# A change to a kernel

A Trainium2 kernel in raw Bass. Each change is traced through the code before it is run; then its result is given, and at the end why.

## The inputs

The reference program's inputs, by name, type and shape:

~~~text
L0_attn_x: float32 [1, 2048, 256]
L0_attn_w_qkv: float32 [256, 768]
L0_attn_w_o: float32 [256, 256]
L0_ffn_ln_w: float32 [256]
L0_ffn_ff_ln_w: float32 [256]
L0_ffn_wq: float32 [256, 2048]
L0_ffn_wk: float32 [256, 512]
L0_ffn_wv: float32 [256, 512]
L0_ffn_wo: float32 [2048, 256]
L0_ffn_gate_w: float32 [256, 8]
L0_ffn_w1: float32 [8, 256, 896]
L0_ffn_w3: float32 [8, 256, 896]
L0_ffn_w2: float32 [8, 896, 256]
~~~

## The kernel

This version passes the check below. Parts that the changes do not touch are left out, as marked.

~~~python
from contextlib import ExitStack
import concourse.bass as bass
import numpy as np
from concourse import mybir
F32 = mybir.dt.float32
F32R = mybir.dt.float32r
BF16 = mybir.dt.bfloat16
ALU = mybir.AluOpType
ACT = mybir.ActivationFunctionType
AX = mybir.AxisListType
P = 128
T = 2048
D = 256
DK = D // P
NT = T // P
CH = 512
NC = T // CH
TPC = CH // P
EPS = 1e-5
NEG = -1e38
HA, HDA = 16, 16
SCALE_A = 1.0 / float(np.sqrt(HDA))
HPT = P // HDA
UA = 2 * D // P
HB, KVB, HDB = 16, 4, 128
SCALE_B = 1.0 / float(np.sqrt(HDB))
REP = HB // KVB
# ... lines 28 to 32 left out
def wait_apart(eng, sem, value, passed):
    eng.wait_ge(sem, value + 1)
    eng.sem_inc(passed, 1)
class Chain:
    def __init__(self, eng, sem, passed, base=0):
        self.eng, self.sem, self.passed, self.base, self.n = eng, sem, passed, base, 0
    def link(self, ins):
        ins.then_inc(self.sem, 1)
        self.n += 1
        wait_apart(self.eng, self.sem, self.base + self.n, self.passed)
class Core:
    def __init__(self, nc, root):
# ... lines 45 to 53 stand in the diff
        self.closed = []
    def keep(self, name, shape, dt=F32):
        return self.root.enter_context(self.nc.sbuf_tensor(name, shape, dt))
    def scratch(self, name, shape, dt=F32):
        return self.nc.dram_tensor(name, shape, dt, kind="Internal").ap()
def phase_sbuf(nc, stack):
    def sb(name, shape, dt=F32):
        return stack.enter_context(nc.sbuf_tensor(name, shape, dt))
    return sb
def raw(ap):
    return ap.bitcast(F32)
def three_products(nc, out, w_hi, w_lo, x_hi, x_lo, first, last):
    nc.tensor.matmul(out, w_hi, x_hi, start=first, stop=False, skip_group_check=True)
    nc.tensor.matmul(out, w_lo, x_hi, start=False, stop=False, skip_group_check=True)
    return nc.tensor.matmul(out, w_hi, x_lo, start=False, stop=last, skip_group_check=True)
def root(core, act, out, var, asked, asked_at, answered):
    act.wait_ge(asked, asked_at + 1)
    core.nc.scalar.activation(out, var, ACT.Sqrt, bias=core.eps[:]).then_inc(answered, 1)
def layer_norm_stats(nc, chain, core, src, answered, answer):
    for t in range(TPC):
        last = nc.vector.bn_stats(core.stats[:, t, :], src(t))
    chain.link(last)
    for t in range(TPC):
        last = nc.vector.bn_aggr(core.mv[:, t, :], core.stats[:, t, :])
# ... lines 78 to 82 left out
        last = nc.vector.bn_stats(core.stats[:, t, :], src(t))
    chain.link(last)
    for t in range(TPC):
        last = nc.vector.bn_aggr(core.mv[:, t, :], core.stats[:, t, :])
# ... lines 87 to 91 left out
def phase_norm(core, tag, mode, hT, gate=None, load=None):
# ... lines 93 to 95 left out
    with ExitStack() as st:
# ... lines 97 to 111 left out
        with nc.Block() as block:
# ... lines 113 to 121 left out
            def _(dve):
# ... lines 123 to 126 left out
                with dve.Fori(0, NC) as c:
                    chain = Chain(dve, chained, core.passed, c * CHAIN)
                    src = core.R if mode == "rms" else core.X
# ... lines 130 to 214 left out
        ps = st.enter_context(nc.psum_tensor("ps_pa", [P, 2, 2, CH], F32))
# ... lines 216 to 219 left out
        stored = [core.sem(f"pa_stored{i}") for i in range(2)]
# ... lines 221 to 294 left out
def phase_attention_a(core, V_all, O_all):
    nc = core.nc
    SR = 4 * HDA
    VW = 32
    NB = 3
# ... lines 300 to 317 left out
        ps = st.enter_context(nc.psum_tensor("ps_aa", [P, 2, 2, CH], F32))
        pm = st.enter_context(nc.psum_tensor("pm_aa", [P, 2, CH], F32))
        po = st.enter_context(nc.psum_tensor("po_aa", [P, CH], F32))
        pt = st.enter_context(nc.psum_tensor("pt_aa", [P, CH], F32))
# ... lines 322 to 327 left out
        scored, exped, valued = core.sem("aa_scored"), core.sem("aa_exped"), core.sem("aa_valued")
        o_copied, o_T, o_summed, o_done = core.sem("aa_o_copied"), core.sem("aa_o_T"), core.sem("aa_o_summed"), core.sem("aa_o_done")
        chained = core.sem("aa_chained")
        def steps(eng, step, peel=0):
# ... lines 332 to 510 left out
                    def finish(i):
                        th = t[0]
                        dve.wait_ge(o_T, th * NC + i + 2)
                        wait(dve, o_done, th * NC + i)
                        src = pt[:, :].rearrange("p (t g v) -> p t v g", t=TPC, v=VW)[:, :, 0:HDA + 1, :]
                        nc.vector.tensor_reduce(osum[:], src, axis=AX.X, op=ALU.add).then_inc(o_summed, 1)
                        dve.wait_ge(o_summed, th * NC + i + 2)
                        nc.vector.reciprocal(orec[:], osum[:, :, HDA:HDA + 1]).then_inc(chained, 1)
                        dve.wait_ge(chained, th * NC + i + 2)
                        nc.vector.tensor_tensor(O_all[:, i * TPC:(i + 1) * TPC, bass.ds(th * HDA, HDA)],
                                                osum[:, :, 0:HDA], orec[:].broadcast_to([P, TPC, HDA]),
                                                ALU.mult).then_inc(o_done, 1)
# ... lines 523 to 543 left out
def phase_output_a(core, O_all, woa_in):
    nc = core.nc
    with ExitStack() as st:
# ... lines 547 to 556 left out
        pt = st.enter_context(nc.psum_tensor("pt_oa", [P, 2, CH], F32))
        py = st.enter_context(nc.psum_tensor("py_oa", [P, 2, CH], F32))
        w_loaded, w_high, w_split = core.sem("oa_w_loaded"), core.sem("oa_w_high"), core.sem("oa_w_split")
        turned, hi_done, lo_done = core.sem("oa_turned"), core.sem("oa_hi"), core.sem("oa_lo")
        y_done, y_out, chained = core.sem("oa_y_done"), core.sem("oa_y_out"), core.sem("oa_chained")
        rooted = core.sem("oa_rooted")
        with nc.Block() as block:
# ... lines 564 to 605 left out
            def _(dve):
# ... lines 607 to 609 left out
                def low(t):
                    dve.wait_ge(hi_done, t + 2)
                    nc.vector.tensor_tensor(ot_lo[:, t % 2, :, :],
                                            pt[:, t % 2, 0:D].rearrange("p (k t) -> p k t", k=DK),
                                            ot_hi[:, t % 2, :, :], ALU.subtract).then_inc(lo_done, 1)
                low(0)
                for t in range(NT):
                    if t + 1 < NT:
                        low(t + 1)
# ... lines 619 to 624 left out
                    ins = nc.vector.tensor_scalar(yn[:], y, mv[:, 0:1], rs[:], ALU.subtract, ALU.mult)
                    ins.then_inc(y_out, 1)
                    dve.wait_ge(y_out, t + 2)
                    chain.link(nc.vector.tensor_tensor(core.X[:, t, :], core.X[:, t, :], yn[:], ALU.add))
def phase_project_b(core, hT, wq_in, wkv_in, cos_in, sin_in):
    nc = core.nc
    hT_hi, hT_lo = hT
# ... lines 632 to 637 stand in the diff
        w_hi = sb("wb_hi", [P, DK, NWC], F32R)
        w_lo = sb("wb_lo", [P, DK, NWC], F32R)
        cos = sb("cos_b", [P, T])
        sin = sb("sin_b", [P, T])
        sw = sb("sw_b", [P, 2, CH])
# ... lines 643 to 645 left out
        v_hi = sb("v_hi_b", [P, 2, KVB * HDB], F32R)
        v_lo = sb("v_lo_b", [P, 2, KVB * HDB], F32R)
        ps = st.enter_context(nc.psum_tensor("ps_pb", [P, 4, CH], F32))
# ... lines 649 to 653 left out
        stored = [core.sem(f"pb_stored{i}") for i in range(2)]
        v_done, v_high, v_low = core.sem("pb_v_done"), core.sem("pb_v_high"), core.sem("pb_v_low")
        v_stored = [core.sem(f"pb_v_stored{i}") for i in range(2)]
        WT = NWC // CH
        pieces = [(dk, w) for dk in range(DK) for w in range(WT)]
        with nc.Block() as block:
            @block.sync
            def _(sp):
# ... lines 662 to 665 left out
                    if n >= 2:
                        sp.wait_ge(w_low, n)
                    sp.dma_start(w_raw[:, n % 2, :, :], wq_in[:, dk, w * 4:(w + 1) * 4, :]).then_inc(loaded[n % 2], 16)
                with sp.Fori(0, NC) as c:
                    for h in range(NH):
# ... lines 671 to 684 stand in the diff
                with pe.Fori(0, NC) as c:
                    for h in range(NH):
                        if h >= 4:
                            pe.wait_ge(cos_done, c * NH + h - 3 + 1)
                            pe.wait_ge(swapped, c * NH + h - 3 + 1)
                        else:
                            pe.wait_ge(cos_done, c * NH + 1)
                            pe.wait_ge(swapped, c * NH + 1)
                        for dk in range(DK):
                            last = three_products(
                                nc, ps[:, h % 4, :], w_hi[:, dk, h * P:(h + 1) * P], w_lo[:, dk, h * P:(h + 1) * P],
                                hT_hi[:, dk, bass.ds(c * CH, CH)], hT_lo[:, dk, bass.ds(c * CH, CH)],
                                dk == 0, dk == DK - 1)
                        last.then_inc(projected, 1)
                pe.wait_ge(cos_done, NC * NH + 1)
                pe.wait_ge(swapped, NC * NH + 1)
# ... lines 701 to 710 left out
            def _(act):
                for n, (dk, w) in enumerate(pieces):
                    act.wait_ge(loaded[n % 2], (n // 2 + 1) * 16 + 1)
                    nc.scalar.activation(w_hi[:, dk, w * CH:(w + 1) * CH],
                                         w_raw[:, n % 2, :, :].rearrange("p a b -> p (a b)"), ACT.Copy).then_inc(w_high, 1)
                with act.Fori(0, NC) as c:
                    for h in range(NH):
                        act.wait_ge(projected, c * NH + h + 2)
                        if h >= 2:
                            act.wait_ge(sin_done, c * NH + h)
                        else:
                            act.wait_ge(sin_done, c * NH + 1)
                        nc.scalar.activation(sw[0:HALF, h % 2, :], ps[HALF:P, h % 4, :], ACT.Copy)
                        nc.scalar.activation(sw[HALF:P, h % 2, :], ps[0:HALF, h % 4, :], ACT.Copy).then_inc(swapped, 1)
# ... lines 725 to 731 stand in the diff
                pool.wait_ge(tab_loaded, 33)
                with pool.Fori(0, NC) as c:
                    for h in range(NH):
                        if h >= 2:
                            pool.wait_ge(r_done, c * NH + h)
                        else:
                            pool.wait_ge(r_done, c * NH + 1)
                        wait_apart(pool, swapped, c * NH + h + 1, core.passed)
                        nc.gpsimd.tensor_tensor(ts[:, h % 2, :], sw[:, h % 2, :], sin[:, bass.ds(c * CH, CH)],
                                                ALU.mult).then_inc(sin_done, 1)
            @block.vector
            def _(dve):
                for n, (dk, w) in enumerate(pieces):
                    dve.wait_ge(w_high, n + 2)
                    nc.vector.tensor_tensor(w_lo[:, dk, w * CH:(w + 1) * CH],
                                            w_raw[:, n % 2, :, :].rearrange("p a b -> p (a b)"),
                                            w_hi[:, dk, w * CH:(w + 1) * CH], ALU.subtract).then_inc(w_low, 1)
                dve.wait_ge(tab_loaded, 33)
                with dve.Fori(0, NC) as c:
                    def cosine(h):
                        dve.wait_ge(swapped, c * NH + h + 2)
                        nc.vector.tensor_tensor(tc[:, h % 2, :], ps[:, h % 4, :], cos[:, bass.ds(c * CH, CH)],
                                                ALU.mult).then_inc(cos_done, 1)
                    dve.wait_ge(r_done, c * NH + 1)
                    cosine(0)
                    for h in range(NH):
                        if h + 1 < NH:
                            dve.wait_ge(r_done, c * NH + h + 1)
# ... lines 760 to 775 stand in the diff
    nc = core.nc
    LEAD = 3
    slots = [TPC * (i + 1) + 1 for i in range(NC)]
    slot0 = [sum(slots[:i]) for i in range(NC)]
    SLOTS = sum(slots)
    tiles0 = [TPC * sum(j + 1 for j in range(i)) for i in range(NC)]
    TILES = TPC * sum(j + 1 for j in range(NC))
    parts = [1, 1, 2, 2]
    part0 = [TPC * sum(parts[:i]) for i in range(NC)]
    PARTS = TPC * sum(parts)
    with ExitStack() as st:
        sb = phase_sbuf(nc, st)
        k_raw = sb("k_raw", [P, T])
        k_hi = sb("k_hi", [P, T], F32R)
        k_lo = sb("k_lo", [P, T], F32R)
        v_hi = sb("v_hi", [P, NT, HDB], F32R)
        v_lo = sb("v_lo", [P, NT, HDB], F32R)
        q_raw = sb("q_raw", [P, 2, CH])
        q_hi = sb("q_hi", [P, 2, CH], F32R)
        q_lo = sb("q_lo", [P, 2, CH], F32R)
        p = sb("p_b", [P, 2, TPC, T])
        pT_hi = sb("pT_hi", [P, 3, CH], F32R)
        pT_lo = sb("pT_lo", [P, 3, CH], F32R)
        mx = sb("mx_b", [P, 4, 2])
        bias = sb("bias_b", [P, 2, TPC])
        rsum = sb("rsum_b", [P, 2, TPC])
        rrec = sb("rrec_b", [P, TPC])
        diag = sb("diag_b", [P, TPC, P])
        r_sb = sb("r_sb_b", [P, CH])
        o_sb = sb("o_sb_b", [P, 2, CH])
# ... lines 806 to 812 stand in the diff
        turned, high, low, valued = (core.sem(f"ab_{n}") for n in ("turned", "high", "low", "valued"))
        inverted, diagonal, spread, spread_out = (core.sem(f"ab_{n}") for n in ("inverted", "diagonal", "spread", "spread_out"))
# ... lines 815 to 821 stand in the diff
            turned_to = 0
            for r in range(TPC):
# ... lines 824 to 830 stand in the diff
                    if turned_to < tiles:
# ... lines 832 to 903 stand in the diff
                            pe.wait_ge(exped, h * NT + (i + 1) * TPC + 1)
                        if n < 3:
                            pe.wait_ge(spread_out, h * NC + 1)
                        elif kt < 3:
                            pe.wait_ge(spread_out, h * NC + i + 1)
                        g = max(0, kt - i * TPC)
                        for r in range(g, TPC):
                            last = nc.tensor.transpose(pt[:, n % 3, r * P:(r + 1) * P],
                                                       p[:, i % 2, r, kt * P:(kt + 1) * P], core.ident[:])
# ... lines 913 to 927 stand in the diff
                        pe.wait_ge(diagonal, h * NC + i + 2)
# ... lines 929 to 981 stand in the diff
                        act.wait_ge(o_ready, h * NC + i + 1)
                        nc.scalar.activation(r_sb[:], pt[:, (slot0[i] + TPC * (i + 1)) % 3, :],
                                             ACT.Copy).then_inc(spread_out, 1)
                    def store(i):
# ... lines 986 to 1067 stand in the diff
        sb = phase_sbuf(nc, st)
        wo = sb("wob", [P, HB, D])
        wo_hi = sb("wob_hi", [P, HB, D], F32R)
        wo_lo = sb("wob_lo", [P, HB, D], F32R)
        o_raw = [sb(f"o_raw{i}", [P, HB, P]) for i in range(2)]
        o_hi = [sb(f"o_hi{i}", [P, HB, P], F32R) for i in range(2)]
        o_lo = [sb(f"o_lo{i}", [P, HB, P], F32R) for i in range(2)]
        py = st.enter_context(nc.psum_tensor("py_ob", [P, 2, CH], F32))
# ... lines 1076 to 1078 left out
        with nc.Block() as block:
            @block.sync
            def _(sp):
                core.open_semaphores(sp)
                sp.dma_start(wo[:], wob_in).then_inc(w_loaded, 16)
                with sp.Fori(0, NT // 2) as j:
                    for i in range(2):
                        sp.wait_ge(lo_done, (2 * j + i - 1 if i == 1 else 2 * j) + 1)
                        sp.dma_start(o_raw[i][:], core.o_b[:, :, bass.ds((2 * j + i) * P, P)]).then_inc(loaded[i], 16)
# ... lines 1088 to 1120 left out
def phase_experts(core, hT, gates, w13_in, w2_in):
# ... lines 1122 to 1124 left out
    with ExitStack() as st:
# ... lines 1126 to 1137 left out
        py = st.enter_context(nc.psum_tensor("py_e", [P, 4, CH], F32))
        loaded, high, low = core.sem("e_loaded"), core.sem("e_w_high"), core.sem("e_w_low")
# ... lines 1140 to 1218 left out
def phase_route(core, gates, tri_in):
    nc = core.nc
    with ExitStack() as st:
# ... lines 1222 to 1229 left out
        loaded, chained, shifted, exped = (core.sem(f"rt_{n}") for n in ("loaded", "chained", "shifted", "exped"))
# ... lines 1231 to 1263 left out
def phase_final(core, out):
    nc = core.nc
    with ExitStack() as st:
        sb = phase_sbuf(nc, st)
        yn = sb("yn_f", [P, TPC, D])
        rooted, stored, chained = core.sem("f_rooted"), core.sem("f_stored"), core.sem("f_chained")
        with nc.Block() as block:
# ... lines 1271 to 1275 left out
            def _(dve):
                for c in range(NC):
                    chain = Chain(dve, chained, core.passed, 5 * c)
                    layer_norm_stats(nc, chain, core, lambda t: core.R[:, c * TPC + t, :], rooted, c + 1)
                    for t in range(TPC):
                        last = nc.vector.tensor_scalar(yn[:, t, :], core.R[:, c * TPC + t, :], core.mv[:, t, 0:1],
                                                       core.rstd[:, t, :], ALU.subtract, ALU.mult)
                    chain.link(last)
                    Xc = core.X[:, c * TPC:(c + 1) * TPC, :]
                    ins = nc.vector.tensor_tensor(Xc, Xc, yn[:], ALU.add)
                    chain.link(ins)
            @block.sync
            def _(sp):
                core.open_semaphores(sp)
                for c in range(NC):
                    sp.wait_ge(chained, 5 * (c + 1) + 1)
                    sp.dma_start(out[:, c * TPC:(c + 1) * TPC, :], core.X[:, c * TPC:(c + 1) * TPC, :]).then_inc(stored, 16)
                sp.wait_ge(stored, NC * 16 + 1)
def program(nc, x, ident, identb, maskq, maskt, wcol, cos_a, sin_a, cos_b, sin_b, wa, woa, wqkv, wob,
            gate, tri, w13, w2, out, stop=99, dbg=None):
# ... lines 1296 to 1304 stand in the diff
        core.ident = core.keep("ident", [P, P])
        core.identb = core.keep("identb", [P, P], BF16)
        core.ones = core.keep("ones", [P, P])
        core.eps = core.keep("eps", [P, 1])
        core.maskq = core.keep("maskq", [P, P], BF16)
        core.maskt = core.keep("maskt", [P, 3 * P + CH], BF16)
        core.wcol = core.keep("wcol", [P, 3, DK])
        core.stats = core.keep("stats", [P, TPC, 6])
        core.mv = core.keep("mv", [P, TPC, 2])
        core.rstd = core.keep("rstd", [P, TPC, 1])
        core.logits = core.keep("logits", [P, NT, NE])
        gates = core.keep("gates", [P, NT, NE])
        gate_w = core.keep("gate_w", [P, DK, NE])
        def load(sp, loaded):
            for dst, src in ((core.X, x), (core.ident, ident), (core.identb, identb), (core.maskq, maskq),
                             (core.maskt, maskt), (core.wcol, wcol), (gate_w, gate)):
                sp.dma_start(dst[:], src).then_inc(loaded, 16)
# ... lines 1322 to 1347 left out
def shape_constants():
    f = np.float32
    pos = np.arange(T, dtype=f)
    half = HDA // 2
# ... lines 1352 to 1361 left out
    maskq = np.where(i[None, :] > i[:, None], NEG, 0.0).astype(bf)
# ... lines 1363 to 1366 left out
    return dict(ident=np.eye(P, dtype=f), identb=np.eye(P, dtype=f).astype(bf), maskq=maskq, maskt=maskt,
                cos_a=cos_a, sin_a=sin_a, cos_b=cos_b, sin_b=sin_b, tri=np.ascontiguousarray(tri))
def layouts(i):
    def rows(w):
# ... lines 1371 to 1405 left out
~~~

## The check

Each version is built for the chip and then run in the instruction-level simulator with its race detector on. The run must end, and the outputs must be finite and agree with the reference within bounds. A version can fail by a data race, a semaphore race, a deadlock, NaN or inf, wrong values, a read of memory that it has not written, or a refusal by the build. The simulator fills memory that was never written with NaN and refuses most reads of bytes that still belong to an earlier tile. The race detector takes semaphore waits and drains, with what follows from them, as order. Queue order serves between TensorE's matmuls and transposes, except in the row-tile case below; on another engine it does not order a compute instruction's write after an earlier compute instruction's read, whatever the distance. It also counts as data races, when nothing orders them, two engines on one PSUM bank and 32-partition quadrant, reads included; two matmuls from different row tiles of one tiling mode into one bank and quadrant; and two Pool instructions in which different Q7 cores both read or both write the same 16 partitions, the cores being counted from each operand's start partition. A wait on an engine's compute instruction covers its earlier compute instructions. Most reads of SBUF or PSUM bytes last written under another tensor's name are refused, padding included.

## Change 1, to the kernel above

~~~diff
--- before.py
+++ after.py
@@ -45,9 +45,11 @@
         self.nc, self.root = nc, root
         self.closed = []
         self.passed = self.sem("passed")
-    def sem(self, name):
-        self.closed.append(self.root.enter_context(self.nc.semaphore(name)))
-        return self.closed[-1]
+    def sem(self, name, plain=False):
+        s = self.root.enter_context(self.nc.semaphore(name))
+        if not plain:
+            self.closed.append(s)
+        return s
     def open_semaphores(self, eng):
         for s in self.closed:
             eng.sem_inc(s, 1)
@@ -632,6 +634,9 @@
     NH = HB + KVB
     HALF = P // 2
     NWC = (HB + 2 * KVB) * HDB
+    def stores_before(h):
+        return sum(2 if k in (HB - 1, NH - 1) else 1 for k in range(h % 2, h, 2))
+    STORES = [stores_before(NH), stores_before(NH + 1)]
     with ExitStack() as st:
         sb = phase_sbuf(nc, st)
         w_raw = sb("wb_raw", [P, 2, 4, P])
@@ -671,14 +676,19 @@
                         sp.wait_ge(r_done, c * NH + h + 2)
                         dst = core.q_b[h] if h < HB else core.k_b[h - HB]
                         sp.dma_start(dst[:, bass.ds(c * CH, CH)], r[:, h % 2, :]).then_inc(stored[h % 2], 16)
+                        if h in (HB - 1, NH - 1):
+                            dst = core.q_b[HB] if h < HB else core.k_b[KVB]
+                            sp.dma_start(dst[:, bass.ds(c * CH, CH)], r[:, h % 2, :]).then_inc(stored[h % 2], 16)
                 for t in range(NT):
                     for part, buf, done in ((0, v_hi, v_high), (1, v_lo, v_low)):
                         sp.wait_ge(done, t + 2)
-                        sp.dma_start(core.v_b[:, part, :, t, :].rearrange("g p d -> p g d"),
+                        sp.dma_start(core.v_b[0:KVB, part, :, t, :].rearrange("g p d -> p g d"),
                                      raw(buf[:, t % 2, :]).rearrange("p (g d) -> p g d", g=KVB)).then_inc(v_stored[t % 2], 16)
+                        sp.dma_start(core.v_b[KVB, part, :, t, :],
+                                     raw(buf[:, t % 2, (KVB - 1) * HDB:])).then_inc(v_stored[t % 2], 16)
                 for i in range(2):
-                    sp.wait_ge(stored[i], NH // 2 * NC * 16 + 1)
-                    sp.wait_ge(v_stored[i], NT // 2 * 32 + 1)
+                    sp.wait_ge(stored[i], STORES[i] * NC * 16 + 1)
+                    sp.wait_ge(v_stored[i], NT // 2 * 64 + 1)
             @block.tensor
             def _(pe):
                 pe.wait_ge(w_low, len(pieces) + 1)
@@ -725,7 +735,7 @@
                 for t in range(NT):
                     act.wait_ge(v_done, t + 2)
                     if t >= 2:
-                        act.wait_ge(v_stored[t % 2], (t // 2) * 32 + 1)
+                        act.wait_ge(v_stored[t % 2], (t // 2) * 64 + 1)
                     nc.scalar.activation(v_hi[:, t % 2, :], ps[:, t % 2, :], ACT.Copy).then_inc(v_high, 1)
             @block.gpsimd
             def _(pool):
@@ -760,16 +770,13 @@
                             cosine(h + 1)
                         dve.wait_ge(sin_done, c * NH + h + 2)
                         dve.wait_ge(cos_done, c * NH + h + 2)
-                        if h >= 2:
-                            dve.wait_ge(stored[h % 2], c * (NH // 2 * 16) + (h // 2) * 16 + 1)
-                        else:
-                            dve.wait_ge(stored[h % 2], c * (NH // 2 * 16) + 1)
+                        dve.wait_ge(stored[h % 2], c * (STORES[h % 2] * 16) + stores_before(h) * 16 + 1)
                         nc.vector.tensor_tensor(r[:, h % 2, :], tc[:, h % 2, :], ts[:, h % 2, :],
                                                 ALU.add).then_inc(r_done, 1)
                 for t in range(NT):
                     dve.wait_ge(v_high, t + 2)
                     if t >= 2:
-                        dve.wait_ge(v_stored[t % 2], (t // 2) * 32 + 1)
+                        dve.wait_ge(v_stored[t % 2], (t // 2) * 64 + 1)
                     nc.vector.tensor_tensor(v_lo[:, t % 2, :], ps[:, t % 2, :], v_hi[:, t % 2, :],
                                             ALU.subtract).then_inc(v_low, 1)
 def phase_attention_b(core):
@@ -806,7 +813,8 @@
         ps = st.enter_context(nc.psum_tensor("ps_ab", [P, T], F32))
         pt = st.enter_context(nc.psum_tensor("pt_ab", [P, 3, CH], F32))
         po = st.enter_context(nc.psum_tensor("po_ab", [P, CH], F32))
-        k_loaded, v_loaded = core.sem("ab_k_loaded"), core.sem("ab_v_loaded")
+        k_loaded = core.sem("ab_k_loaded")
+        v_loaded = [core.sem(f"ab_v_loaded{i}", plain=True) for i in range(2)]
         q_loaded = [core.sem(f"ab_q_loaded{i}") for i in range(2)]
         k_high, k_low, q_high, q_low = (core.sem(f"ab_{n}") for n in ("k_high", "k_low", "q_high", "q_low"))
         scored, maxed, biased, exped = (core.sem(f"ab_{n}") for n in ("scored", "maxed", "biased", "exped"))
@@ -815,7 +823,6 @@
         o_ready = core.sem("ab_o_ready")
         o_stored = [core.sem(f"ab_o_stored{i}") for i in range(2)]
         def beside(i):
-            rows = range(TPC) if i < NC else ()
             tiles = TPC * i
             early = 1 if i == 1 else 0
             order = [("row", 0)] * early
@@ -824,7 +831,9 @@
                 while turned_to < min(tiles, r * i + LEAD):
                     order.append(("turn", turned_to))
                     turned_to += 1
-                if r in rows and r >= early:
+                if i == NC:
+                    order.append(("keys", r))
+                if r >= early:
                     order.append(("row", r))
                 for k in range(r * i, (r + 1) * i):
                     order.append(("product", k))
@@ -832,72 +841,92 @@
                         order.append(("turn", turned_to))
                         turned_to += 1
             return order
-        def heads(eng, group, head):
+        def heads(eng, head):
             with eng.Fori(0, KVB) as g:
-                group(g)
-                with eng.Fori(0, REP) as hh:
-                    head(g, g * REP + hh)
+                with eng.Fori(0, REP - 1) as hh:
+                    head(g, g * REP + hh, False)
+                head(g, g * REP + REP - 1, True)
         with nc.Block() as block:
             @block.sync
             def _(sp):
                 core.open_semaphores(sp)
-                def group(g):
-                    sp.wait_ge(k_low, g + 1)
-                    sp.dma_start(k_raw[:], core.k_b[bass.ds(g, 1), :, :].rearrange("a p t -> (a p) t")).then_inc(k_loaded, 16)
-                    sp.wait_ge(valued, g * (REP * TILES) + 1)
-                    for part, buf in ((0, v_hi), (1, v_lo)):
-                        sp.dma_start(raw(buf[:]), core.v_b[bass.ds(g, 1), part, :, :, :].rearrange("a p t d -> (a p) t d")).then_inc(v_loaded, 16)
-                def head(g, h):
-                    for i in range(NC):
-                        if i >= 2:
-                            sp.wait_ge(q_low, h * NC + i)
-                        else:
-                            sp.wait_ge(q_low, h * NC + 1)
-                        src = core.q_b[bass.ds(h, 1), :, i * CH:(i + 1) * CH].rearrange("a p t -> (a p) t")
-                        sp.dma_start(q_raw[:, i % 2, :], src).then_inc(q_loaded[i % 2], 16)
-                heads(sp, group, head)
+                def load_keys(g):
+                    src = core.k_b[bass.ds(g, 1), :, :].rearrange("a p t -> (a p) t")
+                    sp.dma_start(k_raw[:], src).then_inc(k_loaded, 16)
+                def load_queries(h, i):
+                    src = core.q_b[bass.ds(h, 1), :, i * CH:(i + 1) * CH].rearrange("a p t -> (a p) t")
+                    sp.dma_start(q_raw[:, i % 2, :], src).then_inc(q_loaded[i % 2], 16)
+                def head(g, h, last):
+                    for i in range(1, NC):
+                        sp.wait_ge(q_low, h * NC + i)
+                        load_queries(h, i)
+                    if last:
+                        sp.wait_ge(k_low, (g + 1) * NC + 1)
+                        load_keys(g + 1)
+                    sp.wait_ge(q_low, h * NC + NC)
+                    load_queries(h + 1, 0)
+                load_keys(0)
+                load_queries(0, 0)
+                heads(sp, head)
+                sp.wait_ge(k_loaded, (KVB + 1) * 16 + 1)
                 for i in range(2):
+                    sp.wait_ge(q_loaded[i], (HB * NC // 2 + (i == 0)) * 16 + 1)
                     sp.wait_ge(o_stored[i], HB * NC // 2 * 16 + 1)
             @block.gpsimd
             def _(pool):
-                def head(g, h):
+                def load_values(g, half):
+                    t0 = half * NT // 2
+                    for part, buf in ((0, v_hi), (1, v_lo)):
+                        src = core.v_b[bass.ds(g, 1), part, :, t0:t0 + NT // 2, :].rearrange("a p t d -> (a p) t d")
+                        pool.dma_start(raw(buf[:, t0:t0 + NT // 2, :]), src).then_inc(v_loaded[half], 16)
+                def head(g, h, last):
                     for i in range(NC):
+                        if last and i == NC - 1:
+                            pool.wait_ge(valued, h * TILES + tiles0[i] + NT // 2 + 1)
+                            load_values(g + 1, 0)
                         pool.wait_ge(spread, h * NC + i + 1)
                         wait_apart(pool, inverted, h * NC + i + 1, core.passed)
                         for r in range(TPC):
-                            last = nc.gpsimd.tensor_scalar(diag[:, r, :], core.ident[:], rrec[:, r:r + 1], None, ALU.mult)
-                        last.then_inc(diagonal, 1)
-                heads(pool, lambda g: None, head)
+                            ins = nc.gpsimd.tensor_scalar(diag[:, r, :], core.ident[:], rrec[:, r:r + 1], None, ALU.mult)
+                        ins.then_inc(diagonal, 1)
+                    if last:
+                        pool.wait_ge(valued, (h + 1) * TILES + 1)
+                        load_values(g + 1, 1)
+                load_values(0, 0)
+                load_values(0, 1)
+                heads(pool, head)
+                for half in range(2):
+                    pool.wait_ge(v_loaded[half], (KVB + 1) * 32)
             @block.tensor
             def _(pe):
-                def group(g):
-                    wait_apart(pe, k_low, g + 1, core.passed)
-                def head(g, h):
-                    def row(i, r):
-                        if r == 0:
-                            pe.wait_ge(q_low, h * NC + i + 2)
-                        before = h * NT + i * TPC
-                        if i == 0:
+                def row(g, h, i, r):
+                    if r == 0:
+                        pe.wait_ge(q_low, h * NC + i + 2)
+                        pe.wait_ge(k_low, g * NC + i + 2)
+                    before = h * NT + i * TPC
+                    if i == 0:
+                        if not isinstance(h, int):
                             pe.wait_ge(exped, before + 1)
-                        elif i == 1:
-                            pe.wait_ge(exped, (before - TPC + 2 * r + 2 if r < 2 else before + r - 1) + 1)
-                        else:
-                            pe.wait_ge(exped, before + r + 1)
-                        b0 = r * CH if i == 0 else (r % 2) * 2 * CH if i == 1 else 0
-                        for c in range(i + 1):
-                            w = CH if c < i else (r + 1) * P
-                            wide = max(w, 2 * P)
-                            out = ps[:, b0 + c * CH:b0 + c * CH + wide]
-                            last = three_products(nc, out, q_hi[:, i % 2, r * P:(r + 1) * P],
-                                                  q_lo[:, i % 2, r * P:(r + 1) * P],
-                                                  k_hi[:, c * CH:c * CH + wide], k_lo[:, c * CH:c * CH + wide],
-                                                  True, c < i)
-                            if c == i:
-                                e = b0 + c * CH + w
-                                last = nc.tensor.matmul(ps[:, e - P:e], core.identb[:], core.maskq[:],
-                                                        start=False, stop=True, skip_group_check=True)
-                            if c == i or (i >= 2 and c == 1):
-                                last.then_inc(scored, 1)
+                    elif i == 1:
+                        pe.wait_ge(exped, (before - TPC + 2 * r + 2 if r < 2 else before + r - 1) + 1)
+                    else:
+                        pe.wait_ge(exped, before + r + 1)
+                    b0 = r * CH if i == 0 else (r % 2) * 2 * CH if i == 1 else 0
+                    for c in range(i + 1):
+                        w = CH if c < i else (r + 1) * P
+                        wide = max(w, 2 * P)
+                        out = ps[:, b0 + c * CH:b0 + c * CH + wide]
+                        last = three_products(nc, out, q_hi[:, i % 2, r * P:(r + 1) * P],
+                                              q_lo[:, i % 2, r * P:(r + 1) * P],
+                                              k_hi[:, c * CH:c * CH + wide], k_lo[:, c * CH:c * CH + wide],
+                                              True, c < i)
+                        if c == i:
+                            e = b0 + c * CH + w
+                            last = nc.tensor.matmul(ps[:, e - P:e], core.identb[:], core.maskq[:],
+                                                    start=False, stop=True, skip_group_check=True)
+                        if c == i or (i >= 2 and c == 1):
+                            last.then_inc(scored, 1)
+                def head(g, h, last):
                     def turn(i, kt):
                         n = slot0[i] + kt
                         if kt == 0:
@@ -913,15 +942,15 @@
                         last.then_inc(turned, 1)
                     def product(i, kt):
                         n = tiles0[i] + kt
-                        g = max(0, kt - i * TPC)
+                        m = max(0, kt - i * TPC)
                         pe.wait_ge(low, h * TILES + n + 2)
                         pe.wait_ge(high, h * TILES + n + 2)
-                        if i == 0 and kt == 0:
-                            pe.wait_ge(v_loaded, (g0 + 1) * 32 + 1)
+                        if kt == NT // 2 * (i // 2) and i in (0, 2):
+                            pe.wait_ge(v_loaded[i // 2], (g + 1) * 32)
                         if kt == 0:
                             pe.wait_ge(o_ready, h * NC + i + 1)
-                        last = three_products(nc, po[:, g * P:], v_hi[:, kt, :], v_lo[:, kt, :],
-                                              pT_hi[:, n % 3, g * P:], pT_lo[:, n % 3, g * P:],
+                        last = three_products(nc, po[:, m * P:], v_hi[:, kt, :], v_lo[:, kt, :],
+                                              pT_hi[:, n % 3, m * P:], pT_lo[:, n % 3, m * P:],
                                               kt == 0, kt == TPC * (i + 1) - 1)
                         last.then_inc(valued, 1)
                     def finish(i):
@@ -929,53 +958,53 @@
                         n = slot0[i] + TPC * (i + 1)
                         nc.tensor.matmul(pt[:, n % 3, :], core.ones[:], diag[:].rearrange("p r q -> p (r q)"),
                                          start=True, stop=True, skip_group_check=True).then_inc(spread, 1)
-                    g0 = g
-                    for i in range(NC + 1):
+                    for i in range(1, NC + 1):
                         for what, n in beside(i):
-                            if what == "row":
-                                row(i, n)
+                            if what == "row" and i < NC:
+                                row(g, h, i, n)
+                            elif what == "row":
+                                row(g + last, h + 1, 0, n)
                             elif what == "turn":
                                 turn(i - 1, n)
-                            else:
+                            elif what == "product":
                                 product(i - 1, n)
-                        if i >= 1:
-                            finish(i - 1)
-                heads(pe, group, head)
+                        finish(i - 1)
+                for r in range(TPC):
+                    row(0, 0, 0, r)
+                heads(pe, head)
             @block.scalar
             def _(act):
-                def group(g):
+                def k_split(g, c):
                     act.wait_ge(k_loaded, (g + 1) * 16 + 1)
-                    act.wait_ge(scored, g * (REP * PARTS) + 1)
-                    nc.scalar.activation(k_hi[:], k_raw[:], ACT.Copy).then_inc(k_high, 1)
-                def head(g, h):
-                    def q_split(i):
-                        act.wait_ge(q_loaded[i % 2], h * (NC // 2 * 16) + (i // 2 + 1) * 16 + 1)
-                        if i >= 2:
-                            act.wait_ge(scored, h * PARTS + part0[i - 1] + 1)
-                        else:
-                            act.wait_ge(scored, h * PARTS + 1)
-                        nc.scalar.activation(q_hi[:, i % 2, :], q_raw[:, i % 2, :], ACT.Copy).then_inc(q_high, 1)
-                    def exp_row(i, r):
-                        act.wait_ge(biased, h * NT + i * TPC + r + 2)
-                        if i >= 2:
-                            act.wait_ge(turned, h * TILES + tiles0[i - 1] + 1)
-                        else:
-                            act.wait_ge(turned, h * TILES + 1)
-                        if i >= 2:
-                            act.wait_ge(inverted, h * NC + i)
-                        else:
-                            act.wait_ge(inverted, h * NC + 1)
-                        b0 = r * CH if i == 0 else (r % 2) * 2 * CH if i == 1 else 0
-                        w = (i * TPC + r + 1) * P
-                        nc.scalar.activation(p[:, i % 2, r, 0:w], ps[:, b0:b0 + w], ACT.Exp,
-                                             bias=bias[:, i % 2, r:r + 1], scale=SCALE_B,
-                                             accum_out=rsum[:, i % 2, r:r + 1]).then_inc(exped, 1)
+                    nc.scalar.activation(k_hi[:, c * CH:(c + 1) * CH], k_raw[:, c * CH:(c + 1) * CH],
+                                         ACT.Copy).then_inc(k_high, 1)
+                def q_split(h, i):
+                    act.wait_ge(q_loaded[i % 2], h * (NC // 2 * 16) + (i // 2 + 1) * 16 + 1)
+                    if i >= 1:
+                        act.wait_ge(scored, h * PARTS + part0[i - 1] + 1)
+                    elif not isinstance(h, int):
+                        act.wait_ge(scored, h * PARTS - TPC * parts[NC - 1] + 1)
+                    nc.scalar.activation(q_hi[:, i % 2, :], q_raw[:, i % 2, :], ACT.Copy).then_inc(q_high, 1)
+                def exp_row(h, i, r):
+                    act.wait_ge(biased, h * NT + i * TPC + r + 2)
+                    if i >= 1:
+                        act.wait_ge(turned, h * TILES + tiles0[i - 1] + 1)
+                        act.wait_ge(inverted, h * NC + i)
+                    elif not isinstance(h, int):
+                        act.wait_ge(turned, h * TILES - TPC * NC + 1)
+                        act.wait_ge(inverted, h * NC)
+                    b0 = r * CH if i == 0 else (r % 2) * 2 * CH if i == 1 else 0
+                    w = (i * TPC + r + 1) * P
+                    nc.scalar.activation(p[:, i % 2, r, 0:w], ps[:, b0:b0 + w], ACT.Exp,
+                                         bias=bias[:, i % 2, r:r + 1], scale=SCALE_B,
+                                         accum_out=rsum[:, i % 2, r:r + 1]).then_inc(exped, 1)
+                def head(g, h, last):
                     def high_part(i, kt):
                         n = tiles0[i] + kt
-                        g = max(0, kt - i * TPC)
+                        m = max(0, kt - i * TPC)
                         act.wait_ge(turned, h * TILES + n + 2)
                         act.wait_ge(valued, h * TILES + max(0, n - 2) + 1)
-                        nc.scalar.activation(pT_hi[:, n % 3, g * P:], pt[:, (slot0[i] + kt) % 3, g * P:],
+                        nc.scalar.activation(pT_hi[:, n % 3, m * P:], pt[:, (slot0[i] + kt) % 3, m * P:],
                                              ACT.Copy).then_inc(high, 1)
                     def spread_copy(i):
                         act.wait_ge(spread, h * NC + i + 2)
@@ -986,82 +1015,103 @@
                         act.wait_ge(o_ready, h * NC + i + 2)
                         dst = core.o_b[:, bass.ds(h, 1), i * CH:(i + 1) * CH].rearrange("p a t -> p (a t)")
                         act.dma_start(dst, o_sb[:, i % 2, :]).then_inc(o_stored[i % 2], 16)
-                    q_split(0)
-                    for i in range(NC + 1):
+                    for i in range(1, NC + 1):
+                        if i == NC:
+                            q_split(h + 1, 0)
                         for what, n in beside(i):
                             if what == "row":
-                                exp_row(i, n)
-                                if n == 0 and i + 1 < NC:
-                                    q_split(i + 1)
-                                if n == 1 and i >= 2:
-                                    store(i - 2)
+                                if i < NC:
+                                    exp_row(h, i, n)
+                                else:
+                                    exp_row(h + 1, 0, n)
+                                if n == 1:
+                                    if i == NC:
+                                        q_split(h + 1, 1)
+                                    elif i + 1 < NC:
+                                        q_split(h, i + 1)
+                                    if i >= 2:
+                                        store(i - 2)
                             elif what == "turn":
                                 high_part(i - 1, n)
-                                if i == NC and n == LEAD:
-                                    store(NC - 2)
-                        if i >= 1:
-                            spread_copy(i - 1)
+                            elif what == "keys" and last:
+                                if n == 0:
+                                    act.wait_ge(scored, (h + 1) * PARTS + 1)
+                                k_split(g + 1, n)
+                        spread_copy(i - 1)
                     store(NC - 1)
-                heads(act, group, head)
+                for c in range(NC):
+                    k_split(0, c)
+                q_split(0, 0)
+                for r in range(TPC):
+                    exp_row(0, 0, r)
+                q_split(0, 1)
+                heads(act, head)
             @block.vector
             def _(dve):
-                def group(g):
-                    dve.wait_ge(k_high, g + 2)
-                    nc.vector.tensor_tensor(k_lo[:], k_raw[:], k_hi[:], ALU.subtract).then_inc(k_low, 1)
-                def head(g, h):
-                    def q_split(i):
-                        dve.wait_ge(q_high, h * NC + i + 2)
-                        nc.vector.tensor_tensor(q_lo[:, i % 2, :], q_raw[:, i % 2, :], q_hi[:, i % 2, :],
-                                                ALU.subtract).then_inc(q_low, 1)
-                    def max_row(i, r):
-                        b0 = r * CH if i == 0 else (r % 2) * 2 * CH if i == 1 else 0
-                        w = (i * TPC + r + 1) * P
-                        s0 = h * PARTS + part0[i] + r * parts[i]
-                        cuts = [0, w] if parts[i] == 1 else [0, 2 * CH, w]
-                        for k in range(parts[i]):
-                            dve.wait_ge(scored, s0 + k + 2)
-                            last = nc.vector.tensor_reduce(mx[:, r, k:k + 1], ps[:, b0 + cuts[k]:b0 + cuts[k + 1]],
-                                                           axis=AX.X, op=ALU.max, negate=True)
-                            last.then_inc(maxed, 1)
-                        dve.wait_ge(maxed, s0 + parts[i] + 1)
-                        other = mx[:, r, 1:2] if parts[i] == 2 else mx[:, r, 0:1]
-                        if i < 2:
-                            dve.wait_ge(exped, h * NT + i * TPC + 1)
-                        nc.vector.tensor_scalar(bias[:, i % 2, r:r + 1], mx[:, r, 0:1], other, SCALE_B,
-                                                ALU.min, ALU.mult).then_inc(biased, 1)
+                def k_split(g, c):
+                    dve.wait_ge(k_high, g * NC + c + 2)
+                    nc.vector.tensor_tensor(k_lo[:, c * CH:(c + 1) * CH], k_raw[:, c * CH:(c + 1) * CH],
+                                            k_hi[:, c * CH:(c + 1) * CH], ALU.subtract).then_inc(k_low, 1)
+                def q_split(h, i):
+                    dve.wait_ge(q_high, h * NC + i + 2)
+                    nc.vector.tensor_tensor(q_lo[:, i % 2, :], q_raw[:, i % 2, :], q_hi[:, i % 2, :],
+                                            ALU.subtract).then_inc(q_low, 1)
+                def max_row(h, i, r):
+                    b0 = r * CH if i == 0 else (r % 2) * 2 * CH if i == 1 else 0
+                    w = (i * TPC + r + 1) * P
+                    s0 = h * PARTS + part0[i] + r * parts[i]
+                    cuts = [0, w] if parts[i] == 1 else [0, 2 * CH, w]
+                    for k in range(parts[i]):
+                        dve.wait_ge(scored, s0 + k + 2)
+                        nc.vector.tensor_reduce(mx[:, r, k:k + 1], ps[:, b0 + cuts[k]:b0 + cuts[k + 1]],
+                                                axis=AX.X, op=ALU.max, negate=True).then_inc(maxed, 1)
+                    dve.wait_ge(maxed, s0 + parts[i] + 1)
+                    other = mx[:, r, 1:2] if parts[i] == 2 else mx[:, r, 0:1]
+                    nc.vector.tensor_scalar(bias[:, i % 2, r:r + 1], mx[:, r, 0:1], other, SCALE_B,
+                                            ALU.min, ALU.mult).then_inc(biased, 1)
+                def head(g, h, last):
                     def low_part(i, kt):
                         n = tiles0[i] + kt
-                        g = max(0, kt - i * TPC)
+                        m = max(0, kt - i * TPC)
                         dve.wait_ge(high, h * TILES + n + 2)
-                        nc.vector.tensor_tensor(pT_lo[:, n % 3, g * P:], pt[:, (slot0[i] + kt) % 3, g * P:],
-                                                pT_hi[:, n % 3, g * P:], ALU.subtract).then_inc(low, 1)
+                        nc.vector.tensor_tensor(pT_lo[:, n % 3, m * P:], pt[:, (slot0[i] + kt) % 3, m * P:],
+                                                pT_hi[:, n % 3, m * P:], ALU.subtract).then_inc(low, 1)
                     def invert(i):
                         dve.wait_ge(exped, h * NT + (i + 1) * TPC + 1)
                         dve.wait_ge(diagonal, h * NC + i + 1)
                         nc.vector.reciprocal(rrec[:], rsum[:, i % 2, :]).then_inc(inverted, 1)
                     def output(i):
                         dve.wait_ge(spread_out, h * NC + i + 2)
-                        if i >= 2:
-                            dve.wait_ge(o_stored[i % 2], h * (NC // 2 * 16) + (i // 2) * 16 + 1)
-                        else:
-                            dve.wait_ge(o_stored[i % 2], h * (NC // 2 * 16) + 1)
+                        dve.wait_ge(o_stored[i % 2], h * (NC // 2 * 16) + (i // 2) * 16 + 1)
                         nc.vector.tensor_tensor(o_sb[:, i % 2, :], po[:], r_sb[:], ALU.mult).then_inc(o_ready, 1)
-                    q_split(0)
-                    for i in range(NC + 1):
+                    for i in range(1, NC + 1):
                         if i == NC:
-                            invert(NC - 1)
+                            q_split(h + 1, 0)
                         for what, n in beside(i):
                             if what == "row":
-                                max_row(i, n)
-                                if n == 0 and i + 1 < NC:
-                                    q_split(i + 1)
-                                if n == 0 and i >= 1:
+                                if i < NC:
+                                    max_row(h, i, n)
+                                else:
+                                    max_row(h + 1, 0, n)
+                                if n == 0:
                                     invert(i - 1)
+                                if n == 1:
+                                    if i == NC:
+                                        q_split(h + 1, 1)
+                                    elif i + 1 < NC:
+                                        q_split(h, i + 1)
                             elif what == "turn":
                                 low_part(i - 1, n)
-                        if i >= 1:
-                            output(i - 1)
-                heads(dve, group, head)
+                            elif what == "keys" and last:
+                                k_split(g + 1, n)
+                        output(i - 1)
+                for c in range(NC):
+                    k_split(0, c)
+                q_split(0, 0)
+                for r in range(TPC):
+                    max_row(0, 0, r)
+                q_split(0, 1)
+                heads(dve, head)
 def phase_output_b(core, wob_in):
     nc = core.nc
     with ExitStack() as st:
@@ -1296,9 +1346,9 @@
     with ExitStack() as root:
         core = Core(nc, root)
         core.qk_a = core.scratch("qk_a", [2 * HA, 2, HDA, T])
-        core.q_b = core.scratch("q_b", [HB, P, T])
-        core.k_b = core.scratch("k_b", [KVB, P, T])
-        core.v_b = core.scratch("v_b", [KVB, 2, P, NT, HDB])
+        core.q_b = core.scratch("q_b", [HB + 1, P, T])
+        core.k_b = core.scratch("k_b", [KVB + 1, P, T])
+        core.v_b = core.scratch("v_b", [KVB + 1, 2, P, NT, HDB])
         core.o_b = core.scratch("o_b", [P, HB, T])
         core.X = core.keep("X", [P, NT, D])
         core.R = core.keep("R", [P, NT, D])
~~~

### Trace

1. The hunks, in order.
- `sem(name, plain=False)`: a plain semaphore stays out of `closed`, so it gets no opening +1.
- `phase_project_b`: `stores_before` and `STORES`; extra stores into `q_b[HB]`, `k_b[KVB]` and `v_b[KVB]`; `v_stored` goes from 32 to 64 per tile; the waits on `stored` are rewritten.
- `phase_attention_b`: `v_loaded` becomes two plain semaphores, one per half of `v_hi`/`v_lo`.
- `beside(i)`: rows are also emitted for i = NC (the next head's chunk 0), with "keys" steps.
- `heads`: REP-1 heads in an inner loop, then a peeled one with `last=True`.
- sync: `load_keys`, `load_queries`, prefetch of head h+1 chunk 0, new final waits.
- gpsimd: `load_values` by halves, from the Pool queue.
- tensor: `row` takes g and h; a prologue does four rows; per-chunk `k_low` waits.
- scalar and vector: `k_split` per chunk, `q_split(h, i)`, and rows of the next head.
- `program`: `q_b`, `k_b` and `v_b` gain one entry each.

2. Counts of `stored`. NH = 20, and the doubled stores are at h = 15 and h = 19, both odd. STORES[0] = 10; STORES[1] = 10 + 2 = 12. At h = 17, `stores_before(17)` = 9 (k = 1..15, 15 twice), so both reads of `r[:, 1, :]` by h = 15 are covered. At c = 1, h = 1 the wait is 192 + 1, all 12 stores of trip 0. The end wait is 12*4*16+1. These agree.

3. Counts of `v_stored`. Each t issues two parts times two DMAs, 64 in all. At t = 2 the wait is 64+1, which covers every reader of buffer 0; the end wait is 8*64+1. The slice `(KVB - 1) * HDB:` is 128 columns, matching `v_b[KVB, part, :, t, :]`. The reads of q_b[16], k_b[4] and v_b[4] therefore find written DRAM and are in bounds.

4. V loads from Pool. Does half 0 for g+1 overwrite tiles still in use? Pool waits for raw `valued` h*40 + 24 + 8, meaning products kt 0..7 of i = 3 are done, and half 0 holds kt 0..7. Half 1 waits for (h+1)*40. The PE waits `v_loaded[0]` at i = 0, kt = 0 and `v_loaded[1]` at i = 2, kt = 8, first use in each case. Both DMAs of a half share one semaphore, but the wait takes the full 32, and no third is in flight before `valued` frees the half. With `plain=True` the values without +1 are right: 32 for g = 0, 160 at the end.

5. Keys. `load_keys(g+1)` waits raw `k_low` (g+1)*4, so all four DVE reads of `k_raw` are done. ACT overwrites `k_hi` after `scored` reaches (h+1)*24 raw, the end of the head's scores. `k_lo` follows through `k_high`. The new row (i = 0) waits for chunk 0, and rows i ≥ 1 wait `g * NC + i + 2`, chunks 0..i. At i = 0, `wide` is at most 512, inside chunk 0. Closed.

6. PSUM rows of the next head. `beside(4)` is turns 0-2, keys 0, row 0, products 0-3 with turns 3-6, and so on. Row (h+1, 0, r) waits raw `exped` (h+1)*16, all rows of head h, before writing bank r of `ps`. Row i = 1, r = 0 waits two exps of i = 0 and takes banks 0-1; r = 1 waits four and takes banks 2-3.

7. The removed `exped` wait before `bias`. The path from the old reader is exp → `exped` → PE row wait → `scored` → DVE, and each row of i waits for at least the rows of i-2. For `p` and `rsum` buffer 0, ACT waits raw `turned` (h+1)*40-16 and raw `inverted` (h+1)*4-1, just the i = 2 uses. The order stands without the removed line.

8. Query loads against query splits. ACT's splits: the prologue does (0,0) and (0,1). In head h, `n == 1` gives (h,2) at i = 1 and (h,3) at i = 2; at i = 4 come `q_split(h + 1, 0)` and, at row 1, `q_split(h + 1, 1)`. For head 0 the latter is (1,1), whose load is issued by head 1 of sync after raw `q_low` reaches 4; (0,3) has been split by then, so it proceeds. Middle heads act alike.

9. The last head, h = 15, from `head(g, g * REP + REP - 1, True)` with g = 3. Is there a load for (16, 1)? Sync issues `load_queries(0, 0)`, then per head i = 1, 2, 3 and `load_queries(h + 1, 0)`. Parity 1 gets i = 1 and i = 3 per head: 16*2 = 32 loads, so `q_loaded[1]` ends at 32*16 + 1 = 513. Parity 0 gets 1 + 16*2 = 33.

10. ACT at h = 15, i = 4, n = 1 calls `q_split(16, 1)`, which executes `act.wait_ge(q_loaded[i % 2], h * (NC // 2 * 16) + (i // 2 + 1) * 16 + 1)` = 16*32 + 16 + 1 = 529. The semaphore cannot pass 513. Does any guard skip it? The branch is only `if i == NC:`, without `last` or a test of h, and the Fori values are not compared. The closing sync wait `(HB * NC // 2 + (i == 0)) * 16 + 1` itself expects 513 for parity 1. No head 16 exists in sync.

11. Consequence. ACT stops there, so `high_part` for tiles 7 on never runs; the PE waits on `high`, DVE waits in `q_split(16, 1)` on `q_high`, Pool waits on `valued` or `spread`, and sync waits on `o_stored`. All engines are stuck inside the block.

12. Remaining places. `store(2)` at i = 4, n = 1 follows `output(2)`, which DVE issues before its i = 4 steps. `invert` after row 0 needs only exps already issued. `rrec` reuse waits on `diagonal`. Nothing here stops an earlier head or leaves an unordered access.

13. Weighing. The stall at head 16's chunk 1 follows from counts alone and occurs on every schedule. The printed accesses before it are ordered, and no illegal operand was found. The forecast is a hang in the final head of attention B.

Verdict before the run: it deadlocks (chance of passing: 3 in 100).

### Result

The version deadlocked.

~~~text
DeadlockException: Deadlock detected!
simulate(): machine quiescent with 6 timeline(s) still parked — deadlock:
  The program has branches, so an instruction said to be still to come may never run.
  Core 0: ACT is stuck at I-8400 (EventSemaphore, just before kernel.py:987): ab_q_loaded1 (Sem189) is 513 and must be >= 529. Everything found on this core that adds to it has run; SP I-6084 (DMACopy, kernel.py:858) is the last in program order.
  Core 0: PL is stuck at I-10709 (FusedRegOps, just before kernel.py:881): ab_valued (Sem201) is 632 and must be >= 633. PE I-6343 (Matmult, kernel.py:70) adds 1 on each pass of its loop, and PE is stuck in that loop at I-7546; 79 more instructions would add to it.
  Core 0: SP is stuck at I-6113 (EventSemaphore): ab_o_stored0 (Sem207) is 497 and must be >= 513. ACT I-7792 (DMACopy, kernel.py:1017) adds 16 on each pass of its loop, and ACT is stuck in that loop at I-8400; 3 more instructions would add to it.
  Core 0: DVE is stuck at I-9216 (TensorTensor, kernel.py:1057): ab_q_high (Sem192) is 66 and must be >= 67. ACT I-7727 (Activation, kernel.py:987) adds 1 on each pass of its loop, and ACT is stuck in that loop at I-8400; 7 more instructions would add to it.
  Core 0: PE is stuck at I-7546 (EventSemaphore, just before kernel.py:68): ab_low (Sem200) is 632 and must be >= 633. DVE I-8550 (TensorTensor, kernel.py:1077) adds 1 on each pass of its loop, and DVE is stuck in that loop at I-9216; 79 more instructions would add to it.
~~~

## Trying a fix

Steps 9 and 10 found it: ACT's `q_split(16, 1)` needs `ab_q_loaded1` at 529, while all 32 loads leave 513. The DVE, PE, Pool and SP waits hang on that. SP must supply chunk 1 of padding head 16, and its closing count must include it.

~~~diff
--- before.py
+++ after.py
@@ -869,7 +869,9 @@
                 load_queries(0, 0)
                 heads(sp, head)
+                sp.wait_ge(q_low, HB * NC + 1)
+                load_queries(HB, 1)
                 sp.wait_ge(k_loaded, (KVB + 1) * 16 + 1)
                 for i in range(2):
-                    sp.wait_ge(q_loaded[i], (HB * NC // 2 + (i == 0)) * 16 + 1)
+                    sp.wait_ge(q_loaded[i], (HB * NC // 2 + 1) * 16 + 1)
                     sp.wait_ge(o_stored[i], HB * NC // 2 * 16 + 1)
             @block.gpsimd
~~~

The 33rd load on parity 1 brings the semaphore to 1 + 33 * 16 = 529, which ACT and the closing wait both need. It waits for 64 splits, so chunk (15, 3) has left `q_raw`, and `q_b[16]` is written and in bounds. No wait cycle appears, since (15, 3) was split earlier. The remaining risk is a fault in the final head's tail or a later phase, which the stall hid. Chance of passing: 87 in 100.

The patched version passed the check.

The run confirms that ACT's wait for 529 can now be met and that the final head's tail and the later phases pass; the patched version was not run on a chip. The patch cures the fault and gives up no overlap and no part of the change. The two edits were not tested apart. By the counts the added load is what ends the hang: the old closing count of 513 would be met as well, and ACT itself waits for the added load, so the fix's "must" is too strong for the closing count. The printed lines show no other place to mend.

## Why change 1 failed

The rule is that each chunk of queries that ACT and DVE split past the last head needs its load on SP, or the split must be left out. SP loads a head's chunk 1 only inside that head's own `for i in range(1, NC)`. Before the change SP loaded, and ACT split, all NC chunks inside one head, so the counts matched.

A chip would hang too (not run); the Trainium skill's page Debugging Trainium Hangs lists an unsatisfiable semaphore wait as a cause.

The trace in hindsight. The forecast before the first run was right, and steps 9 and 10 decided it. Step 11 is wrong on one point: it has the PE wait on `high`, but `product` waits for `low` first, and the message names `ab_low` at 632 of 633. Its tile number holds: `beside(4)` emits turns 0 to 6 before row 1, so tile 7 is the first one missing, and 15*40 + 24 + 7 = 631 plus the opening 1 gives the printed 632 for `low` and `valued`. Its "`valued` or `spread`" for Pool is settled as `valued`. The result bears out step 12's claim that no earlier head stops.

To carry over. When a loop is software-pipelined so that each trip also works on the next one, count for the last trip every prefetched item on the producer's side against every wait on the consumers' side, for each buffer parity separately.
